# Expert-choice mask and scan buffers (`equal`, `above`, `scan`) narrowed from float32 to float16 in the SBUF plan

A Trainium2 kernel in raw Bass, reviewed for correctness before it was run.

## The reference

~~~python
import numpy as np
import jax
import jax.numpy as jnp
def _softmax(x, axis=-1):
    return jax.nn.softmax(x, axis=axis)
def _gelu(x):
    return jax.nn.gelu(x, approximate=True)
def _silu(x):
    return jax.nn.silu(x)
def _sigmoid(x):
    return jax.nn.sigmoid(x)
def _layernorm(x, axis=-1, eps=1e-05):
    m = jnp.mean(x, axis=axis, keepdims=True)
    v = jnp.var(x, axis=axis, keepdims=True)
    return (x - m) / jnp.sqrt(v + eps)
def _scatter_add(tgt, idx, src, axis=0):
    return tgt.at[idx].add(src)
def _segment_sum(src, seg, n):
    return jax.ops.segment_sum(src, seg, n)
kernel_name = 'mk_macaron_d1_jaxref_r4_c71fda'
def setup_inputs(seed: int=0):
    np.random.seed(seed)
    _w = jnp.asarray
    def _L0_attn_setup():
        import jax, jax.numpy as jnp
        import numpy as np
        D_MODEL = 256
        key = jax.random.key(seed)
        kx, kq, kk, kv, ko = jax.random.split(key, 5)
        s = 1.0 / np.sqrt(D_MODEL)
        return {'x': jax.random.normal(kx, (4, 1024, D_MODEL), dtype=jnp.float32), 'W_q': jax.random.normal(kq, (D_MODEL, D_MODEL), dtype=jnp.float32) * s, 'W_k': jax.random.normal(kk, (D_MODEL, D_MODEL), dtype=jnp.float32) * s, 'W_v': jax.random.normal(kv, (D_MODEL, D_MODEL), dtype=jnp.float32) * s, 'W_o': jax.random.normal(ko, (D_MODEL, D_MODEL), dtype=jnp.float32) * s}
    _L0_attn_in = _L0_attn_setup()
    def _L0_ffn_setup():
        import jax, jax.numpy as jnp
        import numpy as np
        B, S, H, FF, E = (4, 1024, 256, 1024, 8)
        EPS = 1e-05
        key = jax.random.key(seed)
        ks = jax.random.split(key, 8)
        std = 0.02
        return {'x': jax.random.normal(ks[0], (B, S, H), jnp.float32), 'norm_weight': jnp.ones((H,), jnp.float32), 'router_w': jax.random.normal(ks[1], (E, H), jnp.float32) * std, 'router_b': jnp.zeros((E,), jnp.float32), 'fc1_w': jax.random.normal(ks[2], (E, FF, H), jnp.float32) * std, 'fc1_b': jnp.zeros((E, FF), jnp.float32), 'fc2_w': jax.random.normal(ks[3], (E, H, FF), jnp.float32) * std, 'fc2_b': jnp.zeros((E, H), jnp.float32)}
    _L0_ffn_in = _L0_ffn_setup()
    _d = {'L0_attn_x': _L0_attn_in['x'], 'L0_attn_W_q': _L0_attn_in['W_q'], 'L0_attn_W_k': _L0_attn_in['W_k'], 'L0_attn_W_v': _L0_attn_in['W_v'], 'L0_attn_W_o': _L0_attn_in['W_o'], 'L0_ffn_norm_weight': _L0_ffn_in['norm_weight'], 'L0_ffn_router_w': _L0_ffn_in['router_w'], 'L0_ffn_router_b': _L0_ffn_in['router_b'], 'L0_ffn_fc1_w': _L0_ffn_in['fc1_w'], 'L0_ffn_fc1_b': _L0_ffn_in['fc1_b'], 'L0_ffn_fc2_w': _L0_ffn_in['fc2_w'], 'L0_ffn_fc2_b': _L0_ffn_in['fc2_b']}
    _x0 = _d['L0_attn_x']
    _d['L0_attn_x'] = jax.random.normal(jax.random.fold_in(jax.random.key(seed), 1), (32, 512, 256), dtype=_x0.dtype)
    del _x0
    return _d
def reference(L0_attn_x, L0_attn_W_q, L0_attn_W_k, L0_attn_W_v, L0_attn_W_o, L0_ffn_norm_weight, L0_ffn_router_w, L0_ffn_router_b, L0_ffn_fc1_w, L0_ffn_fc1_b, L0_ffn_fc2_w, L0_ffn_fc2_b):
    def _L0_attn_ref(x, W_q, W_k, W_v, W_o):
        import jax, jax.numpy as jnp
        import numpy as np
        D_MODEL = 256
        B, T, D = x.shape
        q = jnp.einsum('btd,ed->bte', x, W_q)
        k = jnp.einsum('btd,ed->bte', x, W_k)
        v = jnp.einsum('btd,ed->bte', x, W_v)
        scale = 1.0 / jnp.sqrt(jnp.asarray(D, x.dtype))
        scores = jnp.einsum('bqd,bkd->bqk', q, k) * scale
        causal = jnp.tril(jnp.ones((T, T), dtype=bool))
        scores = jnp.where(causal, scores, -jnp.inf)
        att = jax.nn.softmax(scores, axis=-1)
        y = jnp.einsum('bqk,bkd->bqd', att, v)
        out = jnp.einsum('btd,ed->bte', y, W_o)
        return out
    def _L0_ffn_ref(x, norm_weight, router_w, router_b, fc1_w, fc1_b, fc2_w, fc2_b):
        import jax, jax.numpy as jnp
        import numpy as np
        B, S, H, FF, E = (4, 1024, 256, 1024, 8)
        EPS = 1e-05
        b, s, h = x.shape
        T = b * s
        e = router_w.shape[0]
        cap = T // e
        x_flat = x.reshape(T, h)
        xn = x_flat * jax.lax.rsqrt(jnp.mean(x_flat * x_flat, axis=-1, keepdims=True) + EPS) * norm_weight
        logits = xn @ router_w.T + router_b
        probs = jax.nn.softmax(logits, axis=-1)
        gates, idx = jax.lax.top_k(probs.T, cap)
        xe = xn[idx]
        hmid = jnp.einsum('ech,efh->ecf', xe, fc1_w) + fc1_b[:, None, :]
        hmid = jax.nn.gelu(hmid, approximate=False)
        ye = jnp.einsum('ecf,ehf->ech', hmid, fc2_w) + fc2_b[:, None, :]
        flat_idx = idx.reshape(-1)
        weighted = (ye * gates[..., None]).reshape(-1, h)
        out = jnp.zeros((T, h), x.dtype).at[flat_idx].add(weighted)
        gate_sums = jnp.zeros((T, 1), x.dtype).at[flat_idx].add(gates.reshape(-1, 1))
        out = out / jnp.maximum(gate_sums, 1e-09)
        return out.reshape(b, s, h)
    x = L0_attn_x
    x = x + 0.5 * _L0_ffn_ref(_layernorm(x, axis=-1), L0_ffn_norm_weight, L0_ffn_router_w, L0_ffn_router_b, L0_ffn_fc1_w, L0_ffn_fc1_b, L0_ffn_fc2_w, L0_ffn_fc2_b)
    x = x + _L0_attn_ref(_layernorm(x, axis=-1), L0_attn_W_q, L0_attn_W_k, L0_attn_W_v, L0_attn_W_o)
    x = x + 0.5 * _L0_ffn_ref(_layernorm(x, axis=-1), L0_ffn_norm_weight, L0_ffn_router_w, L0_ffn_router_b, L0_ffn_fc1_w, L0_ffn_fc1_b, L0_ffn_fc2_w, L0_ffn_fc2_b)
    return x
_drawn_inputs = setup_inputs
def setup_inputs(seed=0):
    import zlib
    import numpy as np
    out = dict(_drawn_inputs(seed))
    spreads = {'L0_ffn_norm_weight': (1.0, 0.2),
     'L0_ffn_router_b': (0.0, 0.525),
     'L0_ffn_fc1_b': (0.0, 0.276),
     'L0_ffn_fc2_b': (0.0, 0.1)}
    factors = {}
    for name, (base, spread) in spreads.items():
        noise = np.random.default_rng([zlib.crc32(name.encode()), seed]).standard_normal(out[name].shape)
        drawn = base * np.exp(spread * noise) if base else spread * noise
        out[name] = jnp.asarray(drawn.astype(out[name].dtype))
    for name, factor in factors.items():
        out[name] = (out[name] * factor).astype(out[name].dtype)
    return out
~~~

## The kernel before

This version passed the check below.

Parts that the change does not touch are left out, as marked.

~~~python
from contextlib import ExitStack
import concourse.bass as bass
from concourse import mybir
from concourse.alu_op_type import AluOpType as ALU
F32 = mybir.dt.float32
F16 = mybir.dt.float16
BF16 = mybir.dt.bfloat16
I32 = mybir.dt.int32
U32 = mybir.dt.uint32
U16 = mybir.dt.uint16
I16 = mybir.dt.int16
ACT = mybir.ActivationFunctionType
AX = mybir.AxisListType
class Steps:
    def __init__(self, engine, sem):
        self.engine, self.sem, self.n = engine, sem, 0
    def done(self, instruction):
        instruction.then_inc(self.sem, 1)
        self.n = self.n + 1
    def sync(self):
        self.engine.wait_ge(self.sem, self.n)
    def link(self, instruction):
        self.done(instruction)
        self.sync()
def wait(engine, sem, value):
    if value > 0:
        engine.wait_ge(sem, value)
def macaron(nc, x, wq, wk, wv, wo, wo_t, norm_w, router_t, router_b, fc1_t, fc1_b, fc2_t, fc2_b, out):
    P = 128
    B, S, D = x.shape
    T = B * S
    NE, _, FF = fc1_t.shape
    CAP = T // NE
    NT = T // P
    KD = D // P
    KF = FF // P
    TG = S // P
    NG = T // S
    NC = CAP // S
    SLOTS = CAP // P
    FC1 = (2, 3, 7)
    EPS = 1e-5
    WS = 64.0
    HS = 16.0
    YS = WS * HS
    SCORE = 1.0 / (D ** 0.5 * WS)
    XS = 16.0
    BITS = 30
    ROUNDS = ((BITS - 16) // 2, 8)
    SEARCH = sum(ROUNDS)
    OPENS = (0, ROUNDS[0])
    UNITS = [4.0 ** (n - 1 - i) for n in ROUNDS for i in range(n)]
    KEYS = T * NE // P
    FOLD = 64
    KEEP = 4
    TURN = 8
    HF = 4
    PER = P // NE
    RING = 4
    WIDE = 8
    YS_RING = 4
    SOFT = (((0, 10), (10, 20), (20, 28), (28, 32)), ((0, 16), (16, 24), (24, 28), (28, 32)))
    SOON = (22, 30, 34)
    KEYED = NT // PER - 1
    LOWS = (8, 10, 11, 13)
    assert KD == 2 and TG == 4 and NC == 4 and PER * NE == P and NT == P
    xf = x.rearrange("b s d -> (b s) d")
    outf = out.rearrange("b s d -> (b s) d")
    x1_d = nc.dram_tensor("x1_d", [T, D], F32).ap()
    z_d = nc.dram_tensor("z_d", [T, D], F32).ap()
    gate_d = nc.dram_tensor("gate_d", [NE * T, 1], F32).ap()
    def group(d, g):
        return d.rearrange("(g j p) d -> g p j d", p=P, j=TG)[g]
    ctx = ExitStack()
    with ctx:
        def sb(name, shape, dt, stack=ctx):
            return stack.enter_context(nc.sbuf_tensor(name, shape, dt))
        def sem(name):
            return ctx.enter_context(nc.semaphore(name))
        ident = sb("ident", [P, P], F32)
        ident_b = sb("ident_b", [P, P], BF16)
        causal = sb("causal", [P, P], BF16)
        ones = sb("ones", [P, P], F32)
        before = sb("before", [P, P], F32)
        before_h = sb("before_h", [P, P], F16)
        ones_h = sb("ones_h", [P, P], F16)
        apart = sb("apart", [P, P], I32)
        same_one = sb("same_one", [P, P], F16)
        same_neg = sb("same_neg", [P, P], F16)
        ahead_of = sb("ahead_of", [P, SEARCH, 3], F32)
        unit = sb("unit", [P, SEARCH, 3], F32)
        same_two = sb("same_two", [P, P], F16)
        iota_i = sb("iota_i", [P, P], I32)
        slot_row = sb("slot_row", [P, SLOTS * P], F16)
        slot_id = sb("slot_id", [P, SLOTS], F32)
        first_row = sb("first_row", [P, NE, 1], F32)
        tile_at = sb("tile_at", [P, NE], F32)
        one_two_three = sb("one_two_three", [P, 3], F32)
        goals = sb("goals", [P, 2, 2 * FOLD + 3], F16)
        part_i = sb("part_i", [P, 1], I32)
        minus_half = sb("minus_half", [P, 2, TG], F32)
        one_eps = sb("one_eps", [P, 2, TG], F32)
        eps_eps = sb("eps_eps", [P, 2, TG], F32)
        minus_one = sb("minus_one", [P, 2, TG], F32)
        nw = sb("nw", [P, KD], F32)
        nws = sb("nws", [P, KD], F32)
        rb = sb("rb", [P, NE], F32)
        b1 = sb("b1", [P, NE, KF], F32)
        warm = sb("warm", [P, 1], F32)
        rw = sb("rw", [P, KD, NE], F32)
        rws = sb("rws", [P, KD, NE], F32)
        rw_hl = sb("rw_hl", [P, KD, 2, NE], F16)
        lsum = sb("lsum", [P, 2, 2, TG, NE], F32)
        g_h = sb("g_h", [P, KD, D], F16)
        g_l = sb("g_l", [P, KD, D], F16)
        m_h = sb("m_h", [P, KD, D], F16)
        m_l = sb("m_l", [P, KD, D], F16)
        logits = sb("logits", [P, NT, NE], F32)
        mv = sb("mv", [P, RING, TG, 2], F32)
        halves = sb("halves", [P, 2, 2, TG, 4], F32)
        quarter = sb("quarter", [P, 2, TG], F32)
        bst = sb("bst", [P, RING, TG, 6], F32)
        nt = sb("nt", [P, 3, RING, TG], F32)
        zs = sb("zs", [P, WIDE + 2, TG], F32)
        r16 = sb("r16", [P, KD, 2, NE], F32)
        r16_hl = sb("r16_hl", [P, KD, 2, 2, NE], F16)
        rprod = sb("rprod", [P, TG, 2, NE], F32)
        zb = sb("zb", [P, RING, TG], F32)
        zall = sb("zall", [P, NT], F32)
        minus_x = sb("minus_x", [P, P], F16)
        rowv = sb("rowv", [P, 2, P], F32)
        bstx = sb("bstx", [P, TG, 6], F32)
        mvx = sb("mvx", [P, TG, 2], F32)
        cx = sb("cx", [P, TG], F32)
        zsx = sb("zsx", [P, 2, TG], F32)
        zbx = sb("zbx", [P, 2, TG], F32)
        ffn = ExitStack()
        tok = sb("tok", [P, 3, SLOTS], I32)
        gate_at = sb("gate_at", [P, 3, SLOTS], I32)
        weight = sb("weight", [P, 3, SLOTS], F32)
        tok_f = sb("tok_f", [P, SLOTS], F32)
        found = sb("found", [P, SLOTS], F32)
        tally = sb("tally", [P, 3], F16)
        first = sb("first", [P, NE, 1], F32)
        last_of = sb("last_of", [P, NE, 1], F32)
        per_expert = sb("per_expert", [P, 8, NE], F32)
        w1_st = sb("w1_st", [P, KD, FF], F32, ffn)
        w2_st = sb("w2_st", [P, KF, D], F32, ffn)
        b2_st = sb("b2_st", [P, D], F32, ffn)
        gate = sb("gate", [P, NE, P], F32, ffn)
        ginv = sb("ginv", [P, P], F32, ffn)
        counts = sb("counts", [P, NE, P], F16, ffn)
        tile_of = sb("tile_of", [P, SLOTS * P], F16, ffn)
        below = sb("below", [P, SLOTS * P], F16, ffn)
        seen = sb("seen", [P, NC, P], F16, ffn)
        p_r = sb("p_r", [P, NE, P], F32, ffn)
        equal = sb("equal", [P, NE, P], F32, ffn)
        choice = ExitStack()
        above = sb("above", [P, NE, P], F32, choice)
        scan = sb("scan", [P, NE, P], F32, choice)
        choice.close()
        ys_more = sb("ys_more", [P, 2, TG, D], F32, ffn)
        w1_h = sb("w1_h", [P, 2, KD, FF], F16, ffn)
        w1_l = sb("w1_l", [P, 2, KD, FF], F16, ffn)
        w2_h = sb("w2_h", [P, 2, KF, D], F16, ffn)
        w2_l = sb("w2_l", [P, 2, KF, D], F16, ffn)
        b2_now = sb("b2_now", [P, 2, D], F32, ffn)
        xe = sb("xe", [P, 2, TG, D], F32, ffn)
        xs = sb("xs", [P, TG, 2, D], F16, ffn)
        xt = sb("xt", [P, 2, 2, KD, S], F16, ffn)
        hf = sb("hf", [P, HF, S], F32, ffn)
        shared = ExitStack()
        hid_h = sb("hid_h", [P, 2, KF, S], F16, shared)
        hid_l = sb("hid_l", [P, 2, KF, S], F16, shared)
        early = ExitStack()
        wst = sb("wst", [P, 5, KD, D], F32, early)
        wo_r = sb("wo_r", [P, KD, NE], F32, early)
        early.close()
        ys = sb("ys", [P, 2, TG, D], F32, shared)
        yb = sb("yb", [P, 2, TG, D], F32, shared)
        shared.close()
        rout = ExitStack()
        thr = sb("thr", [P, 1], I32, rout)
        cand = sb("cand", [P, 3], F32, rout)
        sel = sb("sel", [P, 3], F32, rout)
        masks = sb("masks", [P, 2, NE * P], F16, rout)
        got = sb("got", [P, 3], F32, rout)
        signs = sb("signs", [P, 3], F16, rout)
        junk_a = sb("junk_a", [P, NE * P], BF16, rout)
        next3 = sb("next3", [P, 3], F32, rout)
        passed = sb("passed", [P, 1], F32, rout)
        below_it = sb("below_it", [P, 1], F32, rout)
        found_f = sb("found_f", [P, 1], F32, rout)
        above_it = sb("above_it", [P, 1], F32, rout)
        over_it = sb("over_it", [P, 1], F32, rout)
        beyond = sb("beyond", [P, 1], F16, rout)
        low_i = sb("low_i", [P, 1], I32, rout)
        top = sb("top", [P, NE * P], BF16, rout)
        junk = sb("junk", [P, 3, NE * P], BF16, rout)
        key_low = sb("key_low", [P, NE * P], U16, rout)
        thr_m = sb("thr_m", [P, P], F32, rout)
        rout.close()
        ffn.close()
        att = ExitStack()
        zz = sb("zz", [P, 2, TG, D], F32, att)
        zr = sb("zr", [P, TG, 2, D], F16, att)
        zc = sb("zc", [P, 3, 2, KD, S], F16, att)
        sigma = sb("sigma", [P, WIDE, TG], F32, att)
        xa = sb("xa", [P, WIDE, TG, D + NE], F32, att)
        u_h = sb("u_h", [P, KD, S], F16, att)
        u_l = sb("u_l", [P, KD, S], F16, att)
        v_h = sb("v_h", [P, 2, TG, D + NE], F16, att)
        v_l = sb("v_l", [P, 2, TG, D + NE], F16, att)
        pr = sb("pr", [P, TG, S], F32, att)
        pt_h = sb("pt_h", [P, 2, S], F16, att)
        pt_l = sb("pt_l", [P, 2, S], F16, att)
        nmax = sb("nmax", [P, TG], F32, att)
        nbias = sb("nbias", [P, TG], F32, att)
        rsum = sb("rsum", [P, 2, TG], F32, att)
        rinv = sb("rinv", [P, TG], F32, att)
        x2 = sb("x2", [P, 2, TG, D + NE], F32, att)
        z2 = sb("z2", [P, 2, TG, D], F32, att)
        xin = sb("xin", [P, WIDE, TG, D], F32, att)
        zt_h = sb("zt_h", [P, 3, KD, S], F16, att)
        zt_l = sb("zt_l", [P, 3, KD, S], F16, att)
        att.close()
        ps = [ctx.enter_context(nc.psum_tensor(f"ps{i}", [P, 2, 512], F32)) for i in range(4)]
        def bank(i):
            return ps[i // 2][:, i % 2, :]
        s_phase = sem("s_phase")
        s_pool, s_dve, s_act = sem("s_pool"), sem("s_dve"), sem("s_act")
        s_const, s_small, s_split = sem("s_const"), sem("s_small"), sem("s_split")
        s_wst = sem("s_wst")
        s_gm, s_gmh = sem("s_gm"), sem("s_gmh")
        s_in = [sem(f"s_in{i}") for i in range(WIDE)]
        s_mv, s_scale, s_z = sem("s_mv"), sem("s_scale"), sem("s_z")
        s_zst = [sem("s_zst0"), sem("s_zst1")]
        s_x2st = [sem("s_x2st0"), sem("s_x2st1")]
        s_tp, s_th, s_rem, s_tl = sem("s_tp"), sem("s_th"), sem("s_rem"), sem("s_tl")
        s_soft, s_share, s_thr = sem("s_soft"), sem("s_share"), sem("s_thr")
        s_cx, s_zsx, s_zbx = sem("s_cx"), sem("s_zsx"), sem("s_zbx")
        s_lg, s_lge = sem("s_lg"), sem("s_lge")
        s_copy = sem("s_copy")
        s_passed = [sem("s_passed0"), sem("s_passed1")]
        s_top = sem("s_top")
        s_first = [sem(f"s_first{t}") for t in range(TG)]
        s_mask = sem("s_mask")
        s_gate, s_gate_d = sem("s_gate"), sem("s_gate_d")
        s_weight = [sem(f"s_weight{c}") for c in range(NC)]
        s_over, s_beyond = sem("s_over"), sem("s_beyond")
        s_cut, s_signs = sem("s_cut"), sem("s_signs")
        s_exp, s_pt, s_prr, s_cnt, s_sum, s_tot = (sem(n) for n in ("s_exp", "s_pt", "s_prr", "s_cnt", "s_sum", "s_tot"))
        s_w1d, s_w2d, s_b2d = sem("s_w1d"), sem("s_w2d"), sem("s_b2d")
        s_w1h, s_w1, s_w2h, s_w2 = sem("s_w1h"), sem("s_w1"), sem("s_w2h"), sem("s_w2")
        s_xe = [sem("s_xe0"), sem("s_xe1")]
        s_sc = [sem(f"s_sc{u}") for u in range(YS_RING)]
        s_xt = [sem("s_xt0"), sem("s_xt1")]
        s_xsh, s_xsl = sem("s_xsh"), sem("s_xsl")
        s_h, s_gelu, s_hh, s_hl = sem("s_h"), sem("s_gelu"), sem("s_hh"), sem("s_hl")
        s_y, s_yb, s_ys = sem("s_y"), sem("s_yb"), sem("s_ys")
        s_tiles, s_pick, s_seen = sem("s_tiles"), sem("s_pick"), sem("s_seen")
        s_idx, s_b2 = sem("s_idx"), sem("s_b2")
        s_s, s_max, s_prob = sem("s_s"), sem("s_max"), sem("s_prob")
        s_ptp, s_pth, s_ptl = sem("s_ptp"), sem("s_pth"), sem("s_ptl")
        s_o, s_x2 = sem("s_o"), sem("s_x2")
        s_u, s_uh, s_ul = sem("s_u"), sem("s_uh"), sem("s_ul")
        s_v, s_vh, s_vl = sem("s_v"), sem("s_vh"), sem("s_vl")
        s_zrh, s_zrl, s_zc = sem("s_zrh"), sem("s_zrl"), sem("s_zc")
        s_rr, s_rrd = sem("s_rr"), sem("s_rrd")
        s_lows = sem("s_lows")
        s_zrw, s_vrh, s_fin = sem("s_zrw"), sem("s_vrh"), sem("s_fin")
        s_rprod = sem("s_rprod")
        s_aux, s_trp = sem("s_aux"), sem("s_trp")
        s_mv2, s_scale2, s_z2 = sem("s_mv2"), sem("s_scale2"), sem("s_z2")
        def landed_rows(n):
            whole, layer = 16 * TG * (n // 2 + 1), n // (NC * NE)
            return whole - 16 * TG * (layer + 1) if n % 2 == 0 else whole
        def batch(layer, b):
            return len(SOFT[0]) * layer + b + 1
        def tiles_of(layer, b):
            lo, hi = SOFT[layer][b]
            return slice(lo * TG, hi * TG)
        LATE = 9
        def scaled(m, t):
            if m < 3:
                return []
            if m in (3, LATE):
                two = 2 * (t % 2)
                return [((0 if m == 3 else m - 2) + t // 2, two), ((0 if m == 3 else m - 2) + t // 2, two + 1)]
            return [(m - 2, t)] if m < LATE else [(m - 1, t)]
        def weighted(m):
            return 4 * m + min(max(m - 4, 0), 4)
        def scattered(m):
            return 0 if m < 4 else 4 * (m - 3) + min(max((m - 9) // 2, 0), 8)
        def scaled_rows(n):
            return (ys if n % YS_RING < 2 else ys_more)[:, n % 2]
        def on(g):
            return 0 <= g < NG
        DEPTH = 6
        WARM = 20
        EARLY = 3
        FINAL = NC * NE
        def final_rows(engine, g):
            for n in (FINAL - NC + g - 1, FINAL - NC + g):
                engine.wait_ge(s_sc[n % YS_RING], 16 * TG * (n // YS_RING + 1))
        def flat(t):
            return t.rearrange("p a b -> p (a b)")
        block = ctx.enter_context(nc.Block())
        ENGINES = 5
        def stage_end(engine, k):
            engine.drain().then_inc(s_phase, 1)
            engine.wait_ge(s_phase, ENGINES * k)
        @block.sync
        def _(sp):
            steps = Steps(sp, None)
            for dst, src in ((nw[:, :], norm_w), (rb[:, :], router_b.rearrange("(a e) -> a e", a=1).broadcast_to([P, NE])),
                             (b1[:, :, :], fc1_b),
                             (rw[:, :, :], router_t.rearrange("(k p) e -> p k e", p=P))):
                sp.dma_start(dst, src).then_inc(s_small, 16)
            def attention_weights():
                for dst, src in ((wst[:, 0], wq.rearrange("(k p) e -> p k e", p=P)),
                                 (wst[:, 1], wk.rearrange("(k p) e -> p k e", p=P)),
                                 (wst[:, 2], wv.rearrange("(k p) e -> p k e", p=P)),
                                 (wst[:, 3], wo_t.rearrange("(k p) e -> p k e", p=P)),
                                 (wst[:, 4], wo.rearrange("(k p) e -> p k e", p=P))):
                    sp.dma_start(dst, src).then_inc(s_wst, 16)
            def scan_turns(i):
                for u in range(WIDE):
                    g = WIDE * i + u
                    wait(sp, s_mv, (g - WIDE) // 2 + 1)
                    wait(sp, s_tp, KD * (g - WIDE + 1))
                    sp.dma_start(xin[:, u], group(xf, g)).then_inc(s_in[u], 16)
            for i in range(NG // WIDE):
                scan_turns(i)
            attention_weights()
            def ffn_loads(layer):
                N0, E0 = layer * NC * NE, layer * NE
                LAST = NC * NE
                def w1_in(E):
                    wait(sp, s_w1, KD * E)
                    sp.dma_start(w1_st[:, :, :], fc1_t[E - E0].rearrange("(k p) f -> p k f", p=P)).then_inc(s_w1d, 16)
                def w2_in(E):
                    wait(sp, s_w2, 4 * E)
                    wait(sp, s_b2, E)
                    sp.dma_start(w2_st[:, :, :], fc2_t[E - E0].rearrange("(k p) d -> p k d", p=P)).then_inc(s_w2d, 16)
                    sp.dma_start(b2_st[:, :], fc2_b[E - E0].rearrange("(a d) -> a d", a=1).broadcast_to([P, D])).then_inc(s_b2d, 16)
                def columns(n):
                    wait(sp, s_h, KF * (n - 1))
                    for t in range(TG):
                        sp.wait_ge(s_xsl, TG * n + t + 1)
                        sp.dma_start_transpose(xt[:, n % 2, :, :, t * P:(t + 1) * P].rearrange("p h k s -> p (h k) s"),
                                               xs[:, t].rearrange("p h d -> p (h d)")).then_inc(s_xt[n % 2], 16)
                w1_in(E0)
                w2_in(E0)
                if layer == 0:
                    sp.dma_start(x1_d.rearrange("(a b) d -> a (b d)", b=8), xf.rearrange("(a b) d -> a (b d)", b=8)).then_inc(s_copy, 16)
                    sp.wait_ge(s_tp, KD * NG)
                    sp.wait_ge(s_mv, NG // 2)
                columns(N0)
                columns(N0 + 1)
# ... lines 361 to 414 left out
        def _(pool):
# ... lines 416 to 484 left out
            def ffn_rows(layer, rows, acc):
                N0, E0 = layer * NC * NE, layer * NE
                LAST = NC * NE
# ... lines 488 to 614 left out
        def _(act):
# ... lines 616 to 681 left out
            def ffn(layer):
                N0, E0 = layer * NC * NE, layer * NE
                LAST = NC * NE
# ... lines 685 to 827 left out
        def _(dve):
# ... lines 829 to 974 left out
            def first_choice(layer):
                thr_0, lim_0, base_0 = thr_b[:, 0:1], lim[:, 0:1], base[:, 0:1]
                p_0, above_0, equal_0, scan_0 = (a[:, 0, :] for a in (p_r, above, equal, scan))
                with nc.allow_low_precision(reason="counts up to 128 are exact in float16"):
                    link(dve.tensor_scalar(above_0, p_0, thr_0, 0.0, ALU.is_gt, ALU.add, accum_out=tally[:, 0:1]))
# ... lines 980 to 996 left out
            def choice_1(layer):
                link(dve.tensor_tensor(above[:, rest, :], p_r[:, rest, :], wide(thr_b[:, rest]), ALU.is_gt))
            def choice_2(layer):
                link(dve.tensor_tensor(equal[:, rest, :], p_r[:, rest, :], wide(thr_b[:, rest]), ALU.is_equal))
            def choice_3(layer):
                link(dve.tensor_tensor_scan(flat(scan[:, rest, :]), flat(equal[:, rest, :]), flat(equal[:, rest, :]), 0.0, ALU.add, ALU.bypass))
            def choice_4(layer):
                steps.done(dve.tensor_reduce(n_above[:, rest], above[:, rest, :], AX.X, ALU.add))
                steps.done(dve.memset(prev[:, 1:2], 0.0))
                link(dve.tensor_copy(prev[:, 2:NE], scan[:, 1:NE - 1, P - 1]))
                dve.tensor_tensor(n_equal[:, rest], scan[:, rest, P - 1], prev[:, rest], ALU.subtract).then_inc(s_aux, 1)
            def choice_5(layer):
                wait_tr(layer, 3)
                link(dve.tensor_scalar(need[:, rest], bank(0)[:, 1:NE], -1.0, float(CAP), ALU.mult, ALU.add))
                link(dve.tensor_tensor(lim[:, rest], need[:, rest], prev[:, rest], ALU.add))
                link(dve.tensor_tensor(scan[:, rest, :], scan[:, rest, :], wide(lim[:, rest]), ALU.is_le))
            def choice_6(layer):
                link(dve.tensor_tensor(scan[:, rest, :], scan[:, rest, :], equal[:, rest, :], ALU.mult))
                dve.tensor_tensor(equal[:, rest, :], scan[:, rest, :], above[:, rest, :], ALU.add).then_inc(s_mask, 1)
                dve.wait_ge(s_mask, layer + 1)
            def choice_7(layer):
                link(dve.tensor_tensor_scan(flat(scan[:, rest, :]), flat(equal[:, rest, :]), flat(equal[:, rest, :]), 0.0, ALU.add, ALU.bypass))
                link(dve.tensor_copy(prev[:, 2:NE], scan[:, 1:NE - 1, P - 1]))
                dve.tensor_tensor(n_mask[:, rest], scan[:, rest, P - 1], prev[:, rest], ALU.subtract).then_inc(s_aux, 1)
            def choice_8(layer):
                wait_tr(layer, 4)
# ... lines 1023 to 1025 left out
                link(dve.tensor_tensor(base[:, rest], at, prev[:, rest], ALU.subtract))
                link(dve.tensor_tensor(counts[:, rest, 0:P - 1], scan[:, rest, 0:P - 1],
                                       base[:, rest].unsqueeze(2).broadcast_to([P, NE - 1, P - 1]), ALU.add))
            def gate_sums(layer):
                link(dve.tensor_tensor(gate[:, :, :], equal[:, :, :], p_r[:, :, :], ALU.mult))
                link(dve.tensor_reduce(ginv[:, :], gate[:, :, :].rearrange("p e t -> p t e"), AX.X, ALU.add))
            def gates(layer):
# ... lines 1033 to 1066 left out
            def ffn(layer):
                N0, E0 = layer * NC * NE, layer * NE
                LAST = NC * NE
# ... lines 1070 to 1294 left out
        def _(pe):
# ... lines 1296 to 1418 left out
            def ffn(layer):
                N0, E0 = layer * NC * NE, layer * NE
                LAST = NC * NE
                def fc1(n, f):
                    E = n // NC
# ... lines 1424 to 1432 left out
                def fc2(n, t):
                    E = n // NC
# ... lines 1435 to 1571 left out
def kernel(L0_attn_x, L0_attn_W_q, L0_attn_W_k, L0_attn_W_v, L0_attn_W_o, L0_ffn_norm_weight, L0_ffn_router_w,
# ... lines 1573 to 1595 left out
    args = {n: nc.dram_tensor(n, a.shape, mybir.dt.from_np(a.dtype), kind="ExternalInput").ap() for n, a in arrays.items()}
    out = nc.dram_tensor("out", arrays["x"].shape, F32, kind="ExternalOutput").ap()
# ... lines 1598 to 1601 left out
~~~

## The change

The buffers of the top-k choice hold only 0/1 masks and running counts, all of which are exact in float16. Storing them in 16 bits lets the Vector engine run the mask operations whose tensors are all 16-bit in its packed mode. It also makes the buffers smaller: 2 KiB less per partition for `equal` and for each of the two overlaid buffers. Probabilities, thresholds, limits and gates stay in float32.

~~~diff
--- before.py
+++ after.py
@@ -153,12 +153,12 @@
         tile_of = sb("tile_of", [P, SLOTS * P], F16, ffn)
         below = sb("below", [P, SLOTS * P], F16, ffn)
         seen = sb("seen", [P, NC, P], F16, ffn)
         p_r = sb("p_r", [P, NE, P], F32, ffn)
-        equal = sb("equal", [P, NE, P], F32, ffn)
+        equal = sb("equal", [P, NE, P], F16, ffn)
         choice = ExitStack()
-        above = sb("above", [P, NE, P], F32, choice)
-        scan = sb("scan", [P, NE, P], F32, choice)
+        above = sb("above", [P, NE, P], F16, choice)
+        scan = sb("scan", [P, NE, P], F16, choice)
         choice.close()
         ys_more = sb("ys_more", [P, 2, TG, D], F32, ffn)
         w1_h = sb("w1_h", [P, 2, KD, FF], F16, ffn)
         w1_l = sb("w1_l", [P, 2, KD, FF], F16, ffn)
~~~

## The check

The check is the build for the chip, then a run in the instruction-level simulator with its race detector on. The run must end, and the outputs must be finite and agree with the reference within bounds. The ways it can end:

A. it passes
B. a data race: two accesses to the same memory (SBUF, PSUM or DRAM) that nothing orders, a PSUM bank conflict among them
C. a semaphore race: a wait that different increments can meet, or an increment or clear that is not ordered with a wait and can change what the wait sees
D. deadlock or hang: instructions wait on each other for ever, whether the build finds the cycle, the simulator stops, or the run times out
E. NaN or inf turns up in an output or on the way
F. wrong values: finite, but they differ from the reference by more than the check allows
G. a read of memory that was never written or still holds another tile's data, or an access out of bounds
H. the build refuses the kernel: no space, an operand or instruction that the hardware rules do not allow, or a check of the builder such as low-precision accumulation
I. the chip stops the program with an error

## The review, before the run

**Numerics.** `choice_3` and `choice_7` scan over 7 × 128 = 896 elements, so the largest count is 896. Float16 is exact to 2048. `above` and `equal` hold 0 or 1. `lim`, `need` and `prev` appear to be slices of `per_expert`, which stays F32. `gate` is F32 and multiplies an exact mask by F32 `p_r`. Safe.

**Builder rules.** `choice_4` reduces F16 `above` into F32 `n_above`, so the accumulation output is wide. The scans in `choice_3` and `choice_7` now write F16 outside the visible `allow_low_precision` block. A builder check there is possible, but nothing shown says that a scan is covered. Mixed F16/F32 `tensor_tensor` inputs are already usual here.

**Overlay of `choice` and `ys_more`.** Before, `above` and `scan` were 4096 bytes each and matched `ys_more[:, 0]` and `ys_more[:, 1]`. Now both lie under `ys_more[:, 0]`, first used by chunk 2. By `scaled`, chunk 2 is scaled at m = 4. Expert 1's `counts` should be ready before then for its gathers, so this is probably safe, though the schedule is not visible.

**Addresses of everything after `equal`.** This deserves the least trust. `ffn` and `att` start at the same base and overlay each other. The dtype change moves every later `ffn` buffer but no `att` buffer.

- `w1_st` through `p_r` end at 37376 bytes per partition.
- Before: `equal` ends at 41472 and `ys_more` at 49664. The four weight halves end at 82432, `b2_now` at 84480, `xe` 92672, `xs` 96768, `xt` 104960, `hf` 113152, `hid_h` 129536 and `hid_l` 145920. So `wst` starts at 145920.
- After: `equal` is 2048 bytes shorter. `ys_more` still takes 8192, so shrinking `above` and `scan` moves nothing further. `wst` starts at 143872.
- `att`: `xa` ends at 58496, `pt_l` at 83328, `z2` at about 100048 and `xin` at 132816. `zt_h` ends at 138960 and `zt_l` at about 145104. Padding the four small tensors to 32 bytes adds only 48.

Before, `wst` cleared the end of `zt_l` by about 800 bytes. Now `zt_l[:, 2]`, at 143056–145104, overlaps `wst[:, 0]`, at 143872–145920, by about 1232 bytes. That covers all of the k = 1 half of that `zt_l` slot and the tail of its k = 0 half. It also covers all of k = 0 of the `wq` staging copy and part of k = 1.

**Are the two live together?** Yes. Sync runs `scan_turns(i)` and then `attention_weights()` with no wait between them. The last turn, g = 31, waits only for `s_tp` ≥ KD·24 = 48 and `s_mv` ≥ 12, so transposes are known done only through group 23. The `wst` DMAs carry only a completion increment, `s_wst`. Meanwhile the scan still splits transposed groups into `zt_h` and `zt_l`. With three slots, groups 23, 26 and 29 use slot 2. The scan code is hidden, but the `s_tp`, `s_th`, `s_rem`, `s_tl` chain and the `s_tp` wait in `scan_turns` place these buffers there. Attention appears to use `zr` and `zc` instead.

Nothing orders the DMA write of `wst[:, 0]` with the compute-engine writes and TensorE reads of `zt_l[:, 2]`. The kernel relied on disjoint addresses. Without the detector, W_q or some router logits would be corrupted.

**Other overlays.** `w1_st`, `w2_st` and `b2_st` lie before `equal` and do not move. `rout` and `shared` move together. `ys_more` still falls on `xa` slots 3–5. `ys` now also touches `zt_l[:, 2]`, but in a later stage. The plan shrinks, so space is no concern.

**Semaphores.** No wait or increment changed, so counts and deadlock freedom stand as before.

Chances: A 8%, B 74%, C 1%, D 1%, E 1%, F 5%, G 1%, H 8%, I 1%.

Forecast: B

## The result

The version failed with a data race.

~~~text
RaceCondition: Single-core race (core 0)
WRITE(zt_l) without proper synchronization with prior op WRITE(wst) that updates s_wst to 16, but this WRITE only waited on s_wst >= 0. The prior op is SDMA packets on HWDGE queue of SP (qSPDynamicHW) engines 0,1,2,3,4,5,6,7,8,9,10,11,12,13,14,15 (#36 on engine 0).
Prior Instruction I-136 :  SP DMACopy out=[dt.float32@wst_set:[[2560, 128], [256, 2], [1, 256]]] in=[dt.float32@wq_set:[[256, 128], [32768, 2], [1, 256]]] queue=qSPDynamicHW mode=Copy oob_is_err=True cce_op=AluOpType.bypass single_packet=False ant_dge_precooked=True  update:S[s_wst]+=16
Current Instruction I-5564 : ACT Activation wait:S[s_rem]>=47 out=[dt.float16@zt_l_set+2048:[[3072, 128], [1, 512]]] in=[dt.float32@ps1_set:[[1024, 128], [1, 512]], 0, 16, 0] func=ActivationFunctionType.Copy  update:S[s_tl]++1
~~~

## The repair

A later version passed the same check. Against the failing version:

~~~diff
--- before.py
+++ after.py
@@ -148,19 +148,19 @@
         w2_st = sb("w2_st", [P, KF, D], F32, ffn)
         b2_st = sb("b2_st", [P, D], F32, ffn)
         gate = sb("gate", [P, NE, P], F32, ffn)
         ginv = sb("ginv", [P, P], F32, ffn)
         counts = sb("counts", [P, NE, P], F16, ffn)
         tile_of = sb("tile_of", [P, SLOTS * P], F16, ffn)
         below = sb("below", [P, SLOTS * P], F16, ffn)
         seen = sb("seen", [P, NC, P], F16, ffn)
         p_r = sb("p_r", [P, NE, P], F32, ffn)
-        equal = sb("equal", [P, NE, P], F16, ffn)
+        equal = sb("equal", [P, 2 * NE, P], F16, ffn)[:, 0:NE, :]
         choice = ExitStack()
         above = sb("above", [P, NE, P], F16, choice)
         scan = sb("scan", [P, NE, P], F16, choice)
         choice.close()
         ys_more = sb("ys_more", [P, 2, TG, D], F32, ffn)
         w1_h = sb("w1_h", [P, 2, KD, FF], F16, ffn)
         w1_l = sb("w1_l", [P, 2, KD, FF], F16, ffn)
         w2_h = sb("w2_h", [P, 2, KF, D], F16, ffn)
         w2_l = sb("w2_l", [P, 2, KF, D], F16, ffn)
~~~

## Why

**The fault.** Each of the three changed lines makes a buffer smaller, but only one of them moves the buffers allocated after the three:

`equal = sb("equal", [P, NE, P], F16, ffn)`

It takes 8 × 128 × 2 = 2048 bytes per partition instead of 4096. `above` and `scan` also shrink, but they are overlaid with `ys_more`, which takes 8192 bytes in either version. Everything in `ffn` after that overlay therefore starts 2048 bytes lower, and `att`, which starts at the same base, does not move.

**Addresses, in bytes per partition from that base:**

- `hid_l` ended at 145920 and now ends at 143872. `wst` starts there.
- `zt_l` starts at 138960 and ends at 145104. Padding the four small tensors to 32 bytes would add 48. Its third slot is 143056 to 145104.
- `wst[:, 0]` is now 143872 to 145920. It shares about 1232 bytes with that slot, of which about 208 lie in the k = 0 half.

Before the change a gap of about 800 bytes kept the two apart.

**The message.** I-136 is the SP copy from `wq` to the start of `wst`, which is `wst[:, 0]`. I-5564 is a ScalarE copy to `zt_l_set+2048`. A slot holds KD × S = 1024 elements and offsets count elements, so this is the third slot, k = 0, with 512 elements. The last 104 or so of them lie on `wst[:, 0]`.

The sync engine issues `attention_weights()` straight after the last `scan_turns(i)`. The last group, g = 31, waits for `s_tp` ≥ KD × 24 = 48 and `s_mv` ≥ 12. Neither counts `s_tl`, which the ScalarE copy raises when it completes. The copy's own wait is for `s_rem` ≥ 47, not for `s_wst`, and the tool reports that it "only waited on s_wst >= 0".

If `s_rem` rises once per half group, 47 = 2 × 23 + 1 is the first half of group 23, and 23 mod 3 = 2 is the third slot. That would make it the last group whose transposes the sync engine waited for, with its split still open. The lines that raise `s_rem` and choose the slot are left out, so this reading is consistent but not proved.

**The repair.** One line changed:

`equal = sb("equal", [P, 2 * NE, P], F16, ffn)[:, 0:NE, :]`

It reserves 16 × 128 × 2 = 4096 bytes and uses the first half. `wst` returns to 145920, past the end of `zt_l`, and the two accesses no longer share bytes. This cures the fault rather than hiding it, since no byte is left to race for. It adds no ordering: the kernel still relies on `wst` lying above `zt_l`, so another shrink of more than roughly 800 bytes before `wst` would bring the clash back.

`above` and `scan` stay F16 and `equal` still holds F16 data in the passing version. Apart from the bytes freed in `equal`, the narrower dtype, the float16 scans and the denser placement under `ys_more` therefore did not cause the reported race.

An alternative is to hold `attention_weights()` until the last split and the last read of `zt_l` are done. It is not run, and the reads are in lines left out.

**Not settled.** One report is printed. It does not show whether other pairs of moved `ffn` buffers and `att` buffers also clashed, or which values would have been wrong.

## On a chip

The hazard is real on a chip: a DMA and ScalarE write the same SBUF bytes with nothing to order them, so the later write can destroy either part of the staged `wq` or part of a `zt_l` slot. The Trainium skill page "Trainium Architecture — The Big Picture" says that engines run in parallel and that unsynchronised access to the same memory is a real hazard. The size of the damage rests on code left out and was not run.

## The review in hindsight

The review was right, and the report matches it closely. It named `wst[:, 0]` and `zt_l[:, 2]`, and said that the overlap takes "the tail of its k = 0 half", which is the half in the message.

Two steps decided it. The first was to stop looking at the three changed buffers and sum the whole plan: "The dtype change moves every later `ffn` buffer but no `att` buffer." It saw that only `equal` counts for the later addresses, because `ys_more` sets the size of its overlay.

The second was to ask whether the two buffers are live together. It put numbers on the last turn's waits, `s_tp` ≥ 48 and `s_mv` ≥ 12, and found no wait between that turn and `attention_weights()`.

Its side suspicions, a builder check on the float16 scans and the new overlay of `scan` with `ys_more[:, 0]`, were left as possible and "probably safe". The passing repair keeps both, which closes them for this check.

## What to carry to other kernels

In a plan where buffers are stacked and stages are overlaid by address, a smaller dtype or shape can move every buffer allocated after it in the same stack. Sum the bytes of both overlaid stacks before and after the change, and list each pair that newly shares bytes. For each pair, look for a semaphore wait between the last use of one and the first write of the other, above all where a DMA prefetches into the next stage. If the only protection was disjoint addresses, keep the reserved size or add the wait, and then check the pairs again.
